# A change to a kernel

A Trainium2 kernel in raw Bass. Each change is traced through the code before it is run; then its result is given, and at the end why.

## The inputs

From the reference program:

~~~python
kernel_name = 'mk_flamingo_gated_d2_seqx_r8_112fb4'
~~~

The reference program's inputs, by name, type and shape:

~~~text
x: float32 [64, 64, 128]
ctx_1024: float32 [64, 64, 128]
g_xattn: float32 [2]
g_ffn: float32 [2]
L0_xattn_wq: float32 [128, 128]
L0_xattn_wk: float32 [128, 128]
L0_xattn_wv: float32 [128, 128]
L0_xattn_wo_w: float32 [128, 128]
L0_xattn_wo_b: float32 [128]
L0_ffn_gate_w: float32 [64, 128]
L0_ffn_gate_bias: float32 [64]
L0_ffn_Wg: float32 [64, 88, 128]
L0_ffn_Wu: float32 [64, 88, 128]
L0_ffn_Wd: float32 [64, 128, 88]
L0_ffn_Sg: float32 [176, 128]
L0_ffn_Su: float32 [176, 128]
L0_ffn_Sd: float32 [128, 176]
L1_xattn_W_q: float32 [128, 128]
L1_xattn_b_q: float32 [128]
L1_xattn_W_k: float32 [128, 128]
L1_xattn_b_k: float32 [128]
L1_xattn_W_v: float32 [128, 128]
L1_xattn_b_v: float32 [128]
L1_xattn_W_o: float32 [128, 128]
L1_xattn_b_o: float32 [128]
L1_ffn_Wg: float32 [128, 8]
L1_ffn_W1: float32 [8, 128, 512]
L1_ffn_b1: float32 [8, 512]
L1_ffn_W2: float32 [8, 512, 128]
L1_ffn_b2: float32 [8, 128]
~~~

## The kernel

This version passes the check below. Parts that the changes do not touch are left out, as marked.

~~~python
import numpy as np
from contextlib import ExitStack
import concourse.bass as bass
from concourse import mybir
ALU = mybir.AluOpType
ACT = mybir.ActivationFunctionType
AX = mybir.AxisListType
F32 = mybir.dt.float32
F32R = mybir.dt.float32r
BF16 = mybir.dt.bfloat16
I32 = mybir.dt.int32
U32 = mybir.dt.uint32
P = 128
BATCH, SEQ, D = 64, 64, 128
TOK = BATCH * SEQ
# ... lines 16 to 19 left out
GTOK = GB * SEQ
GROUPS = TOK // GTOK
LAGS = 6
STEPS = GROUPS + LAGS - 1
FULL = GROUPS + 2
STRIPS = 4
VW = HD + 1
E0, I0, TOPG0 = 64, 88, 4
RSCALE = 2.5
WROW = 2 * I0 + P
TILES = TOK // P
TOPK0 = 8
HALVES = 2
HGROUPS = GROUPS // HALVES
HTILES = TILES // HALVES
CAP = TOK // HALVES + P
BLOCKS = TOK // HALVES * TOPK0 // P + E0
DUMMIES = E0
HROWS = E0 * CAP + DUMMIES * P
ROWS = HALVES * HROWS
ROUND = 12582912.0
NB = 4
SHB = TILES // 2
HRTB = BLOCKS // NB
RTB = HALVES * HRTB
NBT = SHB + RTB
XR = 3
YR = 2
SHIFT_AT = HRTB + 4
PIECES = 4
SOONER = 11
EARLY_GROUPS = SOONER // 2
# ... lines 52 to 60 stand in the diff
ROUTED0 = E0 * I0
CHUNKS = ((ROUTED0 + SHARED) // P + 1, E1 * F1 // P)
CW = (3 * P, 2 * P)
# ... lines 64 to 78 left out
B_LE, B_LT, B_BASE, B_ROW, B_AT, B_OFF, B_SHIFT, B_END = 0, 128, 192, 320, 512, 896, 1024, 1152
# ... lines 80 to 98 left out
def spread_rows():
# ... lines 100 to 115 left out
    for h in range(HALVES):
        mine = slice(h * E1, (h + 1) * E1)
# ... lines 118 to 127 left out
def build(nc, A, out):
    x_dram = A["x"].rearrange("b s d -> (b s) d").rearrange("(t p) d -> p t d", p=P)
    out_dram = out.rearrange("b s d -> (b s) d").rearrange("(t p) d -> p t d", p=P)
    with ExitStack() as ctx:
        def sb(name, shape, dt=F32):
            return ctx.enter_context(nc.sbuf_tensor(name, shape, dt))
        def sem(name):
            return ctx.enter_context(nc.semaphore(name))
        bank = [ctx.enter_context(nc.psum_tensor(f"bank{i}", [P, 512], F32)) for i in range(8)]
        score = bank[0:4]
        w0, w1, w2, w3 = bank[4:8]
# ... lines 139 to 151 left out
        blk = sb("blk", [P, B_END])
        lei = sb("lei", [P, P], BF16)
        ones = sb("ones", [P, P], BF16)
        base = sb("base", [P, HALVES, E0], BF16)
        total = sb("total", [P, HALVES, E0], BF16)
        one = sb("one", [P, 2])
# ... lines 158 to 182 left out
        nblk = sb("nblk", [P, 4, HALVES])
        wtot = sb("wtot", [P, TILES])
        gates = sb("gates", [P, 4])
        tabT = sb("tails", [1, HALVES * E0], I32)
        nblkP = sb("nblkP", [E0, HALVES, P])
        shift_row = sb("shift_row", [P, HALVES, E0])
# ... lines 189 to 223 left out
        with nc.sbuf_tensor("arena", [P, 6144], F32) as arena:
# ... lines 225 to 234 left out
            hT = arena[:, 3968:4992].rearrange("p (u b n) -> p u b n", u=2, b=NB)
# ... lines 236 to 243 left out
        tabW, tabR = tabs[0:1, 0:HALVES * BLOCKS], tabs[0:1, 512:512 + HALVES * BLOCKS]
        work2 = sb("work2", [P, 2, 512])
# ... lines 246 to 259 left out
        rank = sb("rank", [P, 16])
# ... lines 261 to 281 left out
        b_xt, b_xtc, b_gu, b_act, b_h = sem("blk_xt"), sem("blk_xt_copied"), sem("blk_gate_up"), sem("blk_act"), sem("blk_hid")
        b_ht, b_htc, b_y, b_yc = sem("blk_ht"), sem("blk_ht_copied"), sem("blk_down"), sem("blk_y_copied")
        s_cnt, s_nb, s_tab = sem("blocks_summed"), sem("blocks_known"), sem("tables")
        s_mask, s_cum, s_rank, s_key, s_slot = sem("masked"), sem("summed"), sem("ranked"), sem("keyed"), sem("slotted")
        s_shift, s_wk, s_norm, s_comb = sem("keys_shifted"), sem("weights_picked"), sem("weights_scaled"), sem("combined")
# ... lines 287 to 308 left out
            return S
        layers = [layer_semaphores(0), layer_semaphores(1)]
# ... lines 311 to 316 stand in the diff
            _, values = nc.values_load_multi_w_load_instructions(
                table[:, at:at + n], engines=(eng.engine,), min_val=0, max_val=top,
                skip_runtime_bounds_check_because="the table holds clamped block numbers")
            return values
        def slots(step, steps):
            for j in range(steps):
                step(j, *has_group(j))
        @block.sync
        def _(sp):
# ... lines 326 to 331 left out
            def small(L, S):
                pre = f"L{L}_"
                if L == 0:
                    sp.dma_start(gates[:, 0:2], A["g_xattn"].rearrange("(a n) -> a n", a=1).to_broadcast([P, 2])).then_inc(S["others"], 16)
                    sp.dma_start(gates[:, 2:4], A["g_ffn"].rearrange("(a n) -> a n", a=1).to_broadcast([P, 2])).then_inc(S["others"], 16)
# ... lines 337 to 339 left out
                sp.dma_start(brow[:, 0, :], A[pre + "bo"].rearrange("(a n) -> a n", a=1).to_broadcast([P, P])).then_inc(S["others"], 16)
# ... lines 341 to 350 left out
            def load_piece(e, c, times, q, r, n):
                experts, chunks = slice(e, e + 16 * (times - 1) + 1, 16), slice(c, c + 11 * (times - 1) + 1, 11)
# ... lines 353 to 382 left out
            def zero_tails(first_tail, n):
                for at in registers(sp, tabT, first_tail, n, (ROWS - DUMMIES * P - P) * D):
                    sp.dma_start(flat[bass.ds(at, P * D)].rearrange("(p d) -> p d", d=D), zero[:].bitcast(I32)).then_inc(s_tail[first_tail // E0], 16)
            rows = {}
            def load_rows(m):
                if m >= XR:
                    sp.wait_ge(b_xt, SHB + m - XR + 1)
                rows[m] = registers(sp, tabR, m * NB, NB, (ROWS - P) * D)
                for b in range(NB):
                    sp.dma_start(xg[:, m % XR, b, :].bitcast(I32), flat[bass.ds(rows[m][b], P * D)].rearrange("(p d) -> p d", d=D)).then_inc(s_load[m % XR], 16)
# ... lines 393 to 395 left out
            sp.dma_start(blk[:], A["sel0"]).then_inc(s_spread, 16)
# ... lines 397 to 403 left out
            for h in range(HALVES):
                for i in range(DUMMIES):
                    at = h * HROWS + E0 * CAP + i * P
                    sp.dma_start(xs[at:at + P, :], zero[:].bitcast(I32)).then_inc(s_pad, 16)
# ... lines 408 to 426 stand in the diff
                    small(1, layers[1])
            load_mixture()
# ... lines 429 to 446 left out
        def _(pe):
            ident = cst[:, C_ID:C_ID + P]
            def attention(L):
# ... lines 450 to 458 left out
                def step(j, f, m, v, b, r, k, piece=""):
                    F, M, V, B, R, K = j, j - 1, j - 2, j - 3, j - 4, j - 5
                    EL = (E0, E1)[L]
                    def scores():
# ... lines 463 to 484 left out
                    def turn(u):
# ... lines 486 to 494 left out
                    def values(u):
# ... lines 496 to 500 left out
                        for pair in range(4):
                            h = u * 4 + pair % 2 * 2
                            at = pair // 2 * 8 * VW + (u % 2 * 4 + pair % 2 * 2) * VW
                            for b2 in range(2):
                                mm = pe.matmul(w2[b2 * SEQ:(b2 + 1) * SEQ, at:at + 2 * VW],
                                               work2[:, u % 2, pair * P + b2 * SEQ:pair * P + (b2 + 1) * SEQ],
                                               vm[:, V % 3, pair // 2 * 2 + b2, h:h + 2, :], start=True, stop=True,
                                               skip_group_check=True)
# ... lines 509 to 604 left out
                    if v: values(1); turn(2)
                    if m: shift(1)
                    if f: project_k()
                    if v: values(2); turn(3)
                    if m: shift(2)
                    if f: project_q()
# ... lines 611 to 617 stand in the diff
                    pe.wait_ge(l_cum, (h + 1) * HGROUPS)
                    return pe.matmul(w[0:E1, 0:1], total1[:, h, :], ones[:, 0:1], start=True, stop=True, skip_group_check=True)
                if part == 1:
                    pe.wait_ge(l_nb, h * 7 + 5)
                    pe.matmul(w[0:E1, 1:2], blk[0:E1, B_LE:B_LE + E1], nblk1[0:E1, 2, h:h + 1], start=True, stop=True, skip_group_check=True)
                    return pe.matmul(w[:, 128:128 + E1], nblkP1[:, h, :], blk[0:E1, B_LT:B_LT + E1], start=True, stop=True, skip_group_check=True)
# ... lines 624 to 651 stand in the diff
                    m = n - SHB
                    if m >= 0:
# ... lines 654 to 656 left out
                    for b in range(NB if m >= 0 else 2):
                        mm = pe.transpose(bank[n % 2][:, b * P:(b + 1) * P], xg[:, m % XR, b, :] if m >= 0 else xn2all[:, 2 * n + b, :], ident)
                    mm.then_inc(b_xt, 1)
# ... lines 660 to 675 stand in the diff
                            for b in range(2):
                                mm = pe.matmul(out[:, b * 2 * I0:(b + 1) * 2 * I0], xgT[:, n % 2, 2 * h + b, :],
                                               wflat[:, bass.ds(offsets[m][2 * h + b], 2 * I0)], start=True, stop=True, skip_group_check=True)
# ... lines 679 to 690 stand in the diff
                        mm = pe.transpose(bank[6][0:I0, b * P:(b + 1) * P], hm[:, n % 2, b, :], ident)
                    mm.then_inc(b_ht, 1)
                def down(n):
                    m = n - SHB
# ... lines 695 to 703 stand in the diff
                                           wflat[0:I0, bass.ds(offsets[m][b] + 2 * I0, P)], start=True, stop=True, skip_group_check=True)
                    mm.then_inc(b_y, 1)
# ... lines 706 to 708 left out
                for n in range(NBT + 1):
                    if n + 1 < NBT: gate_up(n + 1)
# ... lines 711 to 719 stand in the diff
                pe.wait_ge(l_tab, 3)
                pe.wait_ge(S["probs"], GROUPS * 4)
                pe.wait_ge(S["pt_copied"], GROUPS * 4)
                pe.wait_ge(S["o_done"], GROUPS * 2)
# ... lines 724 to 754 left out
                for i in range(NBLOCKS1):
# ... lines 756 to 765 left out
                    if i == 8: step(FULL + 1, *has_group(FULL + 1), "logits")
                    if i == 9: step(FULL + 1, *has_group(FULL + 1), "rank")
                    if i == 13: step(FULL + 2, *has_group(FULL + 2), "rank")
                    if i in (16, 20, 24):
                        if i == 16:
                            pe.wait_ge(S["lg_read"], GROUPS)
# ... lines 772 to 779 stand in the diff
            def attention(L):
                S = layers[L]
# ... lines 782 to 791 left out
                def step(j, f, m, v, b, r, k, piece=""):
                    F, M, V, B, R, K = j, j - 1, j - 2, j - 3, j - 4, j - 5
                    def mask_values():
                        act.wait_ge(S["vp"], F + 1)
# ... lines 796 to 888 left out
                    if v: copy_turned(3)
                    if m: exps(2)
# ... lines 891 to 899 stand in the diff
                        act.wait_ge(b_gu, 2 * (n - 1))
                    w = NB * P if n >= SHB else 2 * P
                    act.activation(xgT[:, n % 2, :, :].rearrange("p b n -> p (b n)")[:, 0:w], bank[n % 2][:, 0:w], ACT.Copy).then_inc(b_xtc, 1)
                def gate(n):
                    for h in range(2):
                        act.wait_ge(b_gu, 2 * n + h + 1)
                        act.activation(hs[:, n % 2, 2 * h:2 * h + 2, :],
                                       bank[2 + 2 * (n % 2) + h][:, 0:4 * I0].rearrange("p (b g i) -> p b g i", b=2, g=2)[:, :, 0, :],
                                       ACT.Silu).then_inc(b_act, 1)
                def keep_rows(m):
                    act.wait_ge(b_y, SHB + m + 1)
                    if m >= YR:
                        act.wait_ge(s_store[m % YR], m // YR * 16)
                    act.activation(yb[:, m % YR, :, :].rearrange("p b d -> p (b d)"), bank[7][:, :], ACT.Copy).then_inc(b_yc, 1)
                def store_rows(m):
                    act.wait_ge(b_yc, SHB + m + 1)
                    act.dma_start(ys[m * NB * P:(m + 1) * NB * P, :].rearrange("(b p) d -> p b d", p=P), yb[:, m % YR, :, :].bitcast(I32)).then_inc(s_store[m % YR], 16)
                copy_rows(0)
                gate(0)
                copy_rows(1)
                for n in range(NBT + 1):
                    if n + 1 < NBT: gate(n + 1)
# ... lines 922 to 927 stand in the diff
                    act.wait_ge(l_xt, m + 1)
                    if m > 1:
                        act.wait_ge(l_up, (m - 1) * NB)
                    act.activation(xgT1[:, m % 2, :, :].rearrange("p b n -> p (b n)"), bank[0][:, :], ACT.Copy).then_inc(l_xtc, 1)
# ... lines 932 to 943 left out
                for i in range(NBLOCKS1):
# ... lines 945 to 947 left out
                    if i == 1: step(FULL, *has_group(FULL), "logits")
                    if i == 3: step(FULL, *has_group(FULL), "exp")
                    if i == 5: step(FULL, *has_group(FULL), "norm")
                    if i == 7: step(FULL + 1, *has_group(FULL + 1), "turn")
                    if i == 8: step(FULL + 1, *has_group(FULL + 1), "logits")
                    if i == 9: step(FULL + 1, *has_group(FULL + 1), "exp")
# ... lines 954 to 961 stand in the diff
            dve.wait_ge(s_const, 16)
            dve.tensor_copy(idr[:], cst[:, C_ID:C_ID + P]).then_inc(s_setup, 1)
            dve.tensor_copy(idb[:], cst[:, C_ID:C_ID + P]).then_inc(s_setup, 1)
            dve.tensor_copy(band[:], cst[:, C_BAND:C_BAND + 64]).then_inc(s_setup, 1)
            dve.memset(ones[:], 1.0)
            dve.memset(one[:], 1.0)
# ... lines 968 to 970 left out
            def constants_spread():
                dve.wait_ge(s_spread, 32)
                dve.tensor_copy(lei[:], blk[:, B_LE:B_LE + P]).then_inc(s_setup, 1)
                dve.tensor_copy(base1[:].rearrange("p h e -> p (h e)"), blk1[:, K_BASE:K_AT])
                dve.tensor_copy(base[:].rearrange("p h e -> p (h e)"), blk[:, B_BASE:B_ROW]).then_inc(s_setup, 1)
            dve.tensor_copy(vm[:].rearrange("p a b h x -> p (a b h) x")[:, :, HD].rearrange("p (n t) -> p n t", t=2),
                            cst[:, C_JM:C_JM + 2].unsqueeze(1).to_broadcast([P, 3 * GB * HEADS // 2, 2]))
            def attention(L):
                S = layers[L]
                E = (E0, E1)[L]
                def split_row():
                    at = L * 9
                    for i in range(3):
                        dve.wait_ge(s_row, at + 2 * i + 1)
# ... lines 985 to 1012 left out
                    dve.scalar_tensor_tensor(nm[:, tiles], mv[:, tiles, 0], -1.0, rs[:, tiles], ALU.mult, ALU.mult).then_inc(S["neg"], 1)
                def part_stats(part):
                    norm_stats(part, PARTS[part][0], PARTS[part][1] - PARTS[part][0])
                def step(j, f, m, v, b, r, k, piece=""):
                    F, M, V, B, R, K = j, j - 1, j - 2, j - 3, j - 4, j - 5
# ... lines 1018 to 1044 left out
                    def residual():
# ... lines 1046 to 1049 left out
                        xt = x[:, B * GTOK:(B + 1) * GTOK]
                        dve.scalar_tensor_tensor(xt, w1[:, 0:GTOK], gates[:, L:L + 1], xt, ALU.mult, ALU.add).then_inc(S["resid"], 1)
# ... lines 1052 to 1064 left out
                    def score_one():
                        dve.wait_ge(S["lg_read"], R + 1)
                        if R:
                            dve.wait_ge(s_cum, R)
                        dve.tensor_scalar(sc[:], sg[:], 1.0, None, ALU.add).then_inc(S["sig"], 1)
                    def score_two():
                        dve.wait_ge(S["sig"], R * 4 + 1)
                        dve.reciprocal(sc[:], sc[:]).then_inc(S["sig"], 1)
                    def score_three():
                        dve.wait_ge(S["sig"], R * 4 + 2)
                        dve.tensor_tensor(choice[:].rearrange("p (t e) -> p t e", e=E0), sc[:].rearrange("p (t e) -> p t e", e=E0),
                                          brow[:, 1, 0:E0].unsqueeze(1).to_broadcast([P, 2, E0]), ALU.add).then_inc(S["sig"], 1)
                    def score_four():
                        dve.wait_ge(S["sig"], R * 4 + 3)
                        for g in range(16):
                            a = dve.max(gtop[:, g, :], choice[:, g * 8:(g + 1) * 8])
                        a.then_inc(S["sig"], 1)
                    def sum_groups():
                        dve.wait_ge(S["sig"], R * 4 + 4)
                        dve.tensor_tensor(gsum[:], gtop[:, :, 0], gtop[:, :, 1], ALU.add).then_inc(S["route"], 1)
# ... lines 1085 to 1091 left out
                    def ranks(n):
                        done = R * (5, 4)[L] + (1 - L)
                        d, e = cmp[:, 0, :], cmp[:, 1, :]
                        if n:
                            dve.wait_ge(S["route"], done + n)
                        if n == 0:
                            if L == 0:
                                dve.wait_ge(S["route"], done)
                            vals = (sg[:, 0:16] if L else gsum[:]).rearrange("p (t e) -> p t e", t=2)
                            a = dve.tensor_tensor(d.rearrange("p (t i j) -> p t i j", i=8, j=8), vals.unsqueeze(2).to_broadcast([P, 2, 8, 8]),
                                                  vals.unsqueeze(3).to_broadcast([P, 2, 8, 8]), ALU.subtract)
                        elif n == 1:
                            a = dve.scalar_tensor_tensor(e.rearrange("p (t n) -> p t n", t=2), d.rearrange("p (t n) -> p t n", t=2), 0.0,
                                                         cst[:, C_TRI:C_END].unsqueeze(1).to_broadcast([P, 2, 64]), ALU.is_equal, ALU.mult)
                        elif n == 2:
                            a = dve.scalar_tensor_tensor(d, d, 0.0, e, ALU.is_gt, ALU.add)
                        else:
                            a = dve.tensor_reduce(rank[:], d.rearrange("p (i j) -> p i j", j=8), AX.X, ALU.add)
                        a.then_inc(S["route"], 1)
                    def keep_groups():
                        dve.wait_ge(S["route"], R * 5 + 5)
                        dve.scalar_tensor_tensor(masked[:].rearrange("p (g e) -> p g e", e=8), rank[:].unsqueeze(2).to_broadcast([P, 16, 8]),
                                                 float(TOPG0), choice[:].rearrange("p (g e) -> p g e", e=8), ALU.is_lt, ALU.mult).then_inc(S["chain"], 1)
                    def pick_one():
                        dve.wait_ge(S["chain"], R * 3 + 1)
                        for t in range(2):
                            a = dve.max(top8[:, t, :], masked[:, t * E:(t + 1) * E])
                        a.then_inc(S["chain"], 1)
                    def pick_two():
                        dve.wait_ge(S["chain"], R * 3 + 2)
                        for t in range(2):
                            a = dve.match_replace(rest[:, t * E:(t + 1) * E], top8[:, t, :], masked[:, t * E:(t + 1) * E], MASKED)
                        a.then_inc(S["chain"], 1)
                    def pick_three():
                        dve.wait_ge(S["chain"], R * 3 + 3)
                        if R > 3:
                            dve.wait_ge(s_rank, R - 3)
                        dve.tensor_scalar(masks[:, R % 4, 0:2, :], rest[:].rearrange("p (t e) -> p t e", e=E0),
                                          MASKED * 0.5, None, ALU.is_lt).then_inc(s_mask, 1)
                        dve.scalar_tensor_tensor(wst[:, R * 2:R * 2 + 2, :].rearrange("p t e -> p (t e)"), rest[:], MASKED * 0.5, sc[:],
                                                 ALU.is_lt, ALU.mult)
                    def count_rows():
                        dve.wait_ge(s_mask, R + 1)
                        if R > 2:
                            dve.wait_ge(s_rank, R - 2)
                        half = R % HGROUPS == HGROUPS - 1
                        into = total[:, R // HGROUPS, :] if half else masks[:, (R + 1) % 4, 2, :]
                        with nc.allow_low_precision(reason="each sum is a whole number of at most 16"):
                            a = dve.tensor_reduce(into, masks[:, R % 4, :, :].rearrange("p t e -> p e t"), AX.X, ALU.add)
                        if half and R < GROUPS - 1:
                            a = dve.memset(masks[:, (R + 1) % 4, 2, :], 0.0)
                        a.then_inc(s_cum, 1)
# ... lines 1144 to 1181 left out
                    def slot_late_rows(n):
                        spots = picked[:, 2:4, :, :]
                        if n == 0:
# ... lines 1185 to 1191 left out
                            dve.tensor_tensor(spots, chosen[:, K * 2:K * 2 + 2, :, :],
                                              w1[:, 384:384 + 2 * E1].rearrange("p (t e) -> p t e", e=E1).unsqueeze(2).to_broadcast([P, 2, TOPK1, E1]),
                                              ALU.mult).then_inc(l_place, 1)
# ... lines 1195 to 1201 left out
                    def key_rows():
                        dve.wait_ge(s_rank, K + 1)
                        if K % HGROUPS == HGROUPS - 1:
                            tails = slice(K // HGROUPS * E0, (K // HGROUPS + 1) * E0)
                            dve.scalar_tensor_tensor(tabT[:, tails], w1[0:1, 0:E0], float(D), blk[0:1, B_OFF + tails.start:B_OFF + tails.stop],
                                                     ALU.mult, ALU.add).then_inc(s_tab, 1)
                        dve.tensor_tensor(key[:, K * 2:K * 2 + 2, :], w1[:, 384:512].rearrange("p (t e) -> p t e", e=E0),
                                          masks[:, K % 4, 0:2, :], ALU.mult).then_inc(s_key, 1)
                    def top_rows():
                        dve.wait_ge(s_key, K + 1)
                        for t in range(2):
                            a = dve.max(top8p[:, K * 2 + t, :], key[:, K * 2 + t, :])
                        a.then_inc(s_slot, 1)
                    def slot_rows():
                        dve.wait_ge(s_slot, K * 2 + 1)
                        dve.tensor_scalar(slot[:, K * 2:K * 2 + 2, :], top8p[:, K * 2:K * 2 + 2, :], -1.0, None, ALU.add).then_inc(s_slot, 1)
# ... lines 1218 to 1223 stand in the diff
                            for n in range(1, 6): choose(n)
                        if piece == "slots": slot_late_rows(0); slot_late_rows(1)
                        return
                    if L == 0:
                        if m: max_rows(0)
                        if r: score_one()
# ... lines 1230 to 1254 left out
                    else:
# ... lines 1256 to 1279 left out
                        if EARLY_GROUPS <= j + 1 < GROUPS: late_neg(j + 1)
                        for t in range(SOONER + 1, TILES):
                            if combined_at(t) == j: combine(t)
                if L == 0:
                    part_stats(0)
                    part_neg(0)
# ... lines 1286 to 1292 stand in the diff
                if part == 0:
                    n = [nblk1[0:E1, i, h:h + 1] for i in range(4)]
                    dve.tensor_scalar(n[0], w[0:E1, 0:1], P / 2 - 0.5, 1.0 / P, ALU.add, ALU.mult).then_inc(l_nb, 1)
                    dve.wait_ge(l_nb, at + 1)
                    dve.tensor_scalar(n[1], n[0], ROUND, None, ALU.add).then_inc(l_nb, 1)
                    dve.wait_ge(l_nb, at + 2)
                    dve.tensor_scalar(n[2], n[1], -ROUND, None, ALU.add).then_inc(l_nb, 1)
                    dve.wait_ge(l_nb, at + 3)
                    dve.tensor_copy(nblkP1[:, h, :], n[2].to_broadcast([E1, P])).then_inc(l_nb, 1)
                    dve.tensor_scalar(n[3], n[2], -float(P * D), float(CAP * D), ALU.mult, ALU.add).then_inc(l_nb, 1)
                elif part == 1:
                    dve.scalar_tensor_tensor(shift1[:, h, :], w[:, 128:128 + E1], float(P), blk1[:, K_SHIFT + h * E1:K_SHIFT + (h + 1) * E1],
                                             ALU.mult, ALU.add).then_inc(l_nb, 1)
                    dve.tensor_scalar(ends1[:, h, :], blk[0:E1, B_ROW:B_ROW + BLOCKS1], w[0:E1, 1:2], None, ALU.is_ge).then_inc(l_nb, 1)
                else:
                    mine = slice(h * BLOCKS1, (h + 1) * BLOCKS1)
# ... lines 1309 to 1337 stand in the diff
                        if h == 0 and n > 1:
                            dve.wait_ge(b_ht, n - 1)
                        dve.tensor_tensor(hm[:, n % 2, 2 * h:2 * h + 2, :], hs[:, n % 2, 2 * h:2 * h + 2, :],
                                          bank[2 + 2 * (n % 2) + h][:, 0:4 * I0].rearrange("p (b g i) -> p b g i", b=2, g=2)[:, :, 1, :],
                                          ALU.mult).then_inc(b_h, 1)
                def copy_hidden(n):
                    dve.wait_ge(b_ht, n + 1)
                    if n > 1:
                        dve.wait_ge(b_y, n - 1)
                    dve.tensor_copy(hT[0:I0, n % 2, :, :].rearrange("p b n -> p (b n)"), bank[6][0:I0, :]).then_inc(b_htc, 1)
# ... lines 1348 to 1358 stand in the diff
                                                 ALU.is_gt, ALU.mult).then_inc(s_shift, 1)
                        dve.wait_ge(s_shift, at + 1)
                        dve.tensor_tensor(moved, moved, mine, ALU.add).then_inc(s_shift, 1)
                    elif part < 3:
                        dve.wait_ge(s_shift, at + 2)
                        for t in range((part - 1) * HTILES // 2, part * HTILES // 2):
                            a = dve.max(top8y[:, t, :], moved[:, t, :])
                        if part == 2:
                            a.then_inc(s_shift, 1)
                    else:
                        dve.wait_ge(s_shift, at + 3)
                        dve.wait_ge(s_scat[h], HTILES * TOPK0 * 16)
                        dve.tensor_scalar(slot[:, tiles, :], top8y[:], -1.0, None, ALU.add).then_inc(s_shift, 1)
                def pick_weights(t):
# ... lines 1373 to 1375 left out
                    dve.tensor_tensor(found, key[:, t, :].unsqueeze(1).to_broadcast([P, TOPK0, E0]),
                                      top8p[:, t, :].unsqueeze(2).to_broadcast([P, TOPK0, E0]), ALU.is_equal).then_inc(s_wk, 1)
                    dve.wait_ge(s_wk, t * 3 + 1)
                    dve.tensor_tensor(found, found, wst[:, t, :].unsqueeze(1).to_broadcast([P, TOPK0, E0]), ALU.mult).then_inc(s_wk, 1)
                    dve.wait_ge(s_wk, t * 3 + 2)
                    dve.tensor_reduce(wk[:, t, :], found, AX.X, ALU.add).then_inc(s_wk, 1)
                def scale_weights(h):
                    tiles = slice(h * HTILES, (h + 1) * HTILES)
                    sums, mine = wtot[:, tiles], wk[:, tiles, :]
                    dve.wait_ge(s_wk, (h + 1) * HTILES * 3)
                    dve.tensor_reduce(sums, mine, AX.X, ALU.add).then_inc(s_norm, 1)
# ... lines 1387 to 1391 left out
                    dve.scalar_tensor_tensor(mine, mine, gscale[:, 0:1], sums.unsqueeze(2).to_broadcast([P, HTILES, TOPK0]),
                                             ALU.mult, ALU.mult).then_inc(s_norm, 1)
                hidden(0)
                for n in range(NBT + 1):
                    if n + 1 < NBT: hidden(n + 1)
                    if n < NBT: copy_hidden(n)
# ... lines 1398 to 1405 stand in the diff
                        shift_keys(1, m - SHIFT_AT)
                    if 0 <= m < HRTB and m % 3 < 2:
                        pick_weights(m // 3 * 2 + m % 3)
                    if m == HRTB // 2:
                        scale_weights(0)
                    if m == HRTB:
# ... lines 1412 to 1437 left out
                dve.scalar_tensor_tensor(nm[:, tiles], mv[:, tiles, 0], -1.0, rs[:, tiles], ALU.mult, ALU.mult).then_inc(S["neg"], 1)
# ... lines 1439 to 1441 left out
            def combine_part(t, part):
# ... lines 1443 to 1446 left out
                xt = x[:, t * P:(t + 1) * P]
# ... lines 1448 to 1451 left out
            def late_experts(step):
# ... lines 1453 to 1471 left out
                def place_rows(h, part):
                    mine = slice(h * HTILES, (h + 1) * HTILES)
# ... lines 1474 to 1489 left out
                def combine(t):
                    dve.wait_ge(s_gath[t % 4], ((HTILES // 4 + rounds(t % 4)) * TOPK0 + (t // 4 + 1) * TOPK1) * 16)
                    xt = x[:, t * P:(t + 1) * P]
                    for k in range(TOPK1):
                        if k:
                            dve.wait_ge(l_comb, t * TOPK1 + k)
                        dve.scalar_tensor_tensor(xt, yg1[:, t % 4 * TOPK1 + k, :], wk1[:, t, k:k + 1], xt, ALU.mult, ALU.add).then_inc(l_comb, 1)
                for i in range(3):
                    copy_weights(i)
                for i in range(NBLOCKS1):
# ... lines 1500 to 1512 left out
                    if i == 14: step(FULL + 2, *has_group(FULL + 2), "slots")
# ... lines 1514 to 1516 left out
                    if i >= BLOCKS1 + 6 and i % 2 == 0 and (i - BLOCKS1 - 6) // 2 < HTILES:
                        combine((i - BLOCKS1 - 6) // 2)
# ... lines 1519 to 1526 stand in the diff
            def scatter(i):
                g, t, k = i // (2 * TOPK0), i // TOPK0, i % TOPK0
                if i % (2 * TOPK0) == 0:
                    pool.wait_ge(s_slot, g * 2 + 2)
                pool.indirect_dma_start(xs, bass.IndirectOffsetOnAxis(ap=slot[:, t, k:k + 1], axis=0),
                                        xn2all[:, t, :].bitcast(I32), None).then_inc(s_scat[g // HGROUPS], 16)
            def gather(i):
                t, k = i // TOPK0, i % TOPK0
                h = t // HTILES
                if i == 0:
# ... lines 1537 to 1543 stand in the diff
                if k == 0 and t - h * HTILES >= ring:
                    pool.wait_ge(s_comb, (t - ring + 1) * TOPK0)
                elif k == 0 and t - HTILES >= LATE_RING - 4:
# ... lines 1547 to 1556 left out
            def gather_late(i):
# ... lines 1558 to 1561 left out
                if i % (HTILES * TOPK1) == 0:
                    pool.wait_ge(l_place, GROUPS + (h + 1) * 4)
# ... lines 1564 to 1625 left out
def kernel(**inputs):
    import concourse.bacc as _bacc
    from concourse.bass_utils import run_bass_kernel_spmd as _run
    I = {k: np.asarray(v) for k, v in inputs.items()}
# ... lines 1630 to 1653 left out
    w2 = I["L1_ffn_W2"].reshape(CHUNKS[1], P, D).transpose(1, 0, 2)
# ... lines 1655 to 1666 left out
~~~

## The check

Each version is built for the chip and then run in the instruction-level simulator with its race detector on. The run must end, and the outputs must be finite and agree with the reference within bounds. A version can fail by a data race, a semaphore race, a deadlock, NaN or inf, wrong values, a read of memory that it has not written, or a refusal by the build. The simulator fills memory that was never written with NaN and refuses most reads of bytes that still belong to an earlier tile.

## Change 1, to the kernel above

~~~diff
--- before.py
+++ after.py
@@ -52,9 +52,9 @@
 LATE_RING = 7
 COMBINE_AT = [HRTB + 7 + t * 11 // 3 for t in range(SOONER)]
 FILL_GATHERS = (7, 7, 8)
-TABLES_AT = 0
+TABLES_AT = (6, 18)
 LATER = 5
-FIRST_SHIFT = 8
+FIRST_SHIFT = 12
 EARLY = 5
 E1, F1 = 8, 512
 SHARED = 176
@@ -311,6 +311,8 @@
         block = ctx.enter_context(nc.Block())
         def late_stats_at(g):
             return g - 4 if g < HGROUPS else g - 1
+        def table_part(n):
+            return [(h, n - TABLES_AT[h]) for h in range(HALVES) if 0 <= n - TABLES_AT[h] < 4]
         def has_group(j):
             return [0 <= j - lag < GROUPS for lag in range(LAGS)]
         def registers(eng, table, at, n, top):
@@ -408,19 +410,26 @@
                 for i in range(E1):
                     at = h * HROWS1 + E1 * CAP + i * P
                     sp.dma_start(xs1[at:at + P, :], zero[:].bitcast(I32)).then_inc(s_pad, 16)
-            for h in range(HALVES):
-                sp.wait_ge(s_tab, h + 1)
-                for e in range(0, E0, 4):
-                    zero_tails(h * E0 + e, 4)
+            sp.wait_ge(s_tab, 1)
+            for e in range(0, E0, 4):
+                zero_tails(e, 4)
             sp.wait_ge(s_pad, HALVES * (DUMMIES + E1) * 16)
             sp.wait_ge(s_tail[0], E0 * 16)
             sp.wait_ge(s_scat[0], HTILES * TOPK0 * 16)
-            sp.wait_ge(s_tab, 4)
+            sp.wait_ge(layers[0]["vp"], GROUPS)
+            sp.wait_ge(layers[0]["qp"], GROUPS)
+            sp.wait_ge(s_tab, 3)
             for m in range(RTB):
                 if m == HRTB:
                     sp.wait_ge(s_tail[1], E0 * 16)
                     sp.wait_ge(s_scat[1], HTILES * TOPK0 * 16)
+                    sp.wait_ge(s_tab, 6)
                 load_rows(m)
+                if m == 4:
+                    sp.wait_ge(s_tab, 4)
+                if 4 <= m < 4 + E0 // 8:
+                    for e in (0, 4):
+                        zero_tails(E0 + (m - 4) * 8 + e, 4)
                 if m == HRTB // 2:
                     sp.wait_ge(s_slot, GROUPS * 2)
                     first_weights(1, layers[1])
@@ -611,7 +620,7 @@
                     if k: rank_rows()
                     if v: values(3)
                     if m: shift(3)
-                slots(step, FULL if L else STEPS)
+                slots(step, FULL)
                 return step
             def late_tables(h, part, w):
                 if part == 0:
@@ -624,28 +633,28 @@
                 pe.wait_ge(l_nb, h * 7 + 7)
                 pe.matmul(w[0:1, 192:192 + BLOCKS1], one[0:E1, 0:1], ends1[:, h, :], start=True, stop=True, skip_group_check=True)
                 return pe.matmul(w[0:1, 256:256 + BLOCKS1], nblk1[0:E1, 3, h:h + 1], ends1[:, h, :], start=True, stop=True, skip_group_check=True)
-            def block_tables(part):
+            def block_tables(h, part):
+                mine = slice(h * BLOCKS, (h + 1) * BLOCKS)
                 if part == 0:
-                    pe.wait_ge(s_cum, GROUPS)
-                    pe.wait_ge(s_key, GROUPS)
-                    for h in range(HALVES):
-                        mm = pe.matmul(w2[0:E0, h:h + 1], total[:, h, :], ones[:, 0:1], start=True, stop=True, skip_group_check=True)
+                    pe.wait_ge(s_cum, (h + 1) * HGROUPS)
+                    mm = pe.matmul(w2[0:E0, h:h + 1], total[:, h, :], ones[:, 0:1], start=True, stop=True, skip_group_check=True)
                 elif part == 1:
-                    pe.wait_ge(s_nb, 4 + HALVES)
-                    pe.matmul(w2[0:E0, 4:4 + HALVES], blk[0:E0, B_LE:B_LE + E0], nblk[0:E0, 2, :], start=True, stop=True, skip_group_check=True)
-                    for h in range(HALVES):
-                        mm = pe.matmul(w2[:, 128 + h * E0:128 + (h + 1) * E0], nblkP[:, h, :], blk[0:E0, B_LT:B_BASE], start=True, stop=True, skip_group_check=True)
+                    pe.wait_ge(s_nb, h * 6 + 5)
+                    pe.matmul(w2[0:E0, 4 + h:5 + h], blk[0:E0, B_LE:B_LE + E0], nblk[0:E0, 2, h:h + 1], start=True, stop=True, skip_group_check=True)
+                    mm = pe.matmul(w2[:, 128 + h * E0:128 + (h + 1) * E0], nblkP[:, h, :], blk[0:E0, B_LT:B_BASE], start=True, stop=True, skip_group_check=True)
                 elif part == 2:
-                    pe.wait_ge(s_nb, 4 + 2 * HALVES)
-                    mm = pe.matmul(w2[0:1, 0:HALVES * BLOCKS], one[0:E0, 0:1], work2[0:E0, 0, 0:HALVES * BLOCKS], start=True, stop=True, skip_group_check=True)
+                    pe.wait_ge(s_nb, h * 6 + 6)
+                    mm = pe.matmul(w2[0:1, mine], one[0:E0, 0:1], work2[0:E0, 0, mine], start=True, stop=True, skip_group_check=True)
                 else:
-                    pe.wait_ge(s_tab, HALVES + 1)
-                    for h in range(HALVES):
-                        mm = pe.matmul(w2[0:1, h * BLOCKS:(h + 1) * BLOCKS], nblk[0:E0, 3, h:h + 1], work2[0:E0, 0, h * BLOCKS:(h + 1) * BLOCKS],
-                                       start=True, stop=True, skip_group_check=True)
+                    pe.wait_ge(s_tab, (2, 5)[h])
+                    mm = pe.matmul(w2[0:1, mine], nblk[0:E0, 3, h:h + 1], work2[0:E0, 0, mine], start=True, stop=True, skip_group_check=True)
                 mm.then_inc(s_cnt, 1)
-            def experts():
+            def experts(step):
+                S = layers[0]
                 pe.wait_ge(s_wexp, N_EXP)
+                pe.wait_ge(S["probs"], GROUPS * 4)
+                pe.wait_ge(S["pt_copied"], GROUPS * 4)
+                pe.wait_ge(S["o_done"], GROUPS * 2)
                 ident = cst[:, C_ID:C_ID + P]
                 offsets = {}
                 def turn_rows(n):
@@ -660,16 +669,19 @@
                 def gate_up(n):
                     m = n - SHB
                     pe.wait_ge(b_xtc, n + 1)
-                    if m == 0:
-                        pe.wait_ge(s_tab, HALVES + 1)
+                    if m in (0, HRTB):
+                        pe.wait_ge(s_tab, (2, 5)[m // HRTB])
                     if m >= 0:
                         offsets[m] = registers(pe, tabW, m * NB, NB, (E0 - 1) * WROW)
-                    if n == 1:
+                    if n == SHB + 1:
                         pe.wait_ge(s_key, GROUPS)
+                        pe.wait_ge(b_yc, SHB)
                     for h in range(2):
-                        if n > 1:
+                        if 0 < n <= SHB:
+                            pe.wait_ge(b_h, 2 * (n - 1) + h + 1)
+                        elif n > SHB + 1:
                             pe.wait_ge(b_h, 2 * (n - 2) + h + 1)
-                        out = bank[2 + 2 * (n % 2) + h]
+                        out = bank[(2 + 2 * (n % 2) if m >= 0 else 2) + h]
                         if m < 0:
                             mm = pe.matmul(out[:, 0:4 * I0], xgT[:, n % 2, h, :], wexp[:, E0:E0 + 2, 0:2 * I0], start=True, stop=True)
                         else:
@@ -679,12 +691,8 @@
                         mm.then_inc(b_gu, 1)
                 def turn_hidden(n):
                     pe.wait_ge(b_h, 2 * n + 2)
-                    if n == TABLES_AT + 1:
-                        pe.wait_ge(s_nb, 1)
-                    if n == TABLES_AT + 2:
-                        pe.wait_ge(s_nb, 4 + 2 * HALVES)
-                    if TABLES_AT + 3 <= n < TABLES_AT + 5:
-                        pe.wait_ge(s_tab, n - TABLES_AT)
+                    for h, part in table_part(n - 1):
+                        pe.wait_ge((s_nb, s_nb, s_tab, s_tab)[part], h * 6 + (1, 6)[part] if part < 2 else (part, 3 + part)[h])
                     if n:
                         pe.wait_ge(b_htc, n)
                     for b in range(NB):
@@ -695,9 +703,11 @@
                     pe.wait_ge(b_htc, n + 1)
                     if n:
                         pe.wait_ge(b_yc, n)
+                    if m == 0:
+                        pe.wait_ge(S["lg_read"], GROUPS)
                     for b in range(NB):
                         if m < 0:
-                            mm = pe.matmul(bank[7][:, b // 2 * P:(b // 2 + 1) * P], hT[0:I0, n % 2, b, :],
+                            mm = pe.matmul(bank[4][:, b // 2 * P:(b // 2 + 1) * P], hT[0:I0, n % 2, b, :],
                                            wexp[0:I0, E0 + b % 2, 2 * I0:WROW], start=b % 2 == 0, stop=b % 2 == 1, skip_group_check=True)
                         else:
                             mm = pe.matmul(bank[7][:, b * P:(b + 1) * P], hT[0:I0, n % 2, b, :],
@@ -711,9 +721,15 @@
                     if n + 2 < NBT: turn_rows(n + 2)
                     if n < NBT: turn_hidden(n)
                     if n: down(n - 1)
-                    if TABLES_AT <= n < TABLES_AT + 4:
+                    for h, part in table_part(n):
                         pe.wait_ge(b_htc, n + 1)
-                        block_tables(n - TABLES_AT)
+                        block_tables(h, part)
+                    if n == 0: step(FULL, *has_group(FULL), "attn"); step(FULL, *has_group(FULL), "turn")
+                    if n == 1: step(FULL, *has_group(FULL), "out"); step(FULL, *has_group(FULL), "logits")
+                    if n == 3: step(FULL, *has_group(FULL), "rank")
+                    if n == 5: step(FULL + 1, *has_group(FULL + 1), "turn"); step(FULL + 1, *has_group(FULL + 1), "rank")
+                    if n == 6: step(FULL + 1, *has_group(FULL + 1), "logits")
+                    if n == 10: step(FULL + 2, *has_group(FULL + 2), "rank")
             def late_experts(step):
                 S = layers[1]
                 pe.wait_ge(s_ffw, N_MIX)
@@ -772,8 +788,7 @@
                         late_tables(1, i // 4 - 4, bank[7]).then_inc(l_sum, 1)
                 down(NBLOCKS1 - 2)
                 down(NBLOCKS1 - 1)
-            attention(0)
-            experts()
+            experts(attention(0))
             late_experts(attention(1))
         @block.scalar
         def _(act):
@@ -891,9 +906,9 @@
                     if f and L == 0: mask_keys()
                     if b: norm2_apply()
                     if m: exps(3)
-                slots(step, FULL if L else STEPS)
+                slots(step, FULL)
                 return step
-            def experts():
+            def experts(step):
                 def copy_rows(n):
                     act.wait_ge(b_xt, n + 1)
                     if n > 1:
@@ -922,6 +937,11 @@
                     if n + 2 < NBT: copy_rows(n + 2)
                     if n > SHB: keep_rows(n - 1 - SHB)
                     if n > SHB + 1: store_rows(n - SHB - 2)
+                    if n == 0: step(FULL, *has_group(FULL), "attn"); step(FULL, *has_group(FULL), "turn")
+                    if n == 1: step(FULL, *has_group(FULL), "logits")
+                    if n == 4: step(FULL, *has_group(FULL), "norm")
+                    if n == 5: step(FULL + 1, *has_group(FULL + 1), "turn")
+                    if n == 6: step(FULL + 1, *has_group(FULL + 1), "logits")
                 store_rows(RTB - 1)
             def late_experts(step):
                 def copy_rows(m):
@@ -954,8 +974,7 @@
                     if i % NB == 1 and m + 1 < RT1: copy_rows(m + 1)
                     if i % NB == 3 and m: store_rows(m - 1)
                 store_rows(RT1 - 1)
-            attention(0)
-            experts()
+            experts(attention(0))
             late_experts(attention(1))
         @block.vector
         def _(dve):
@@ -1218,6 +1237,10 @@
                     if piece:
                         if piece == "resid": residual()
                         if piece == "neg": norm2_neg()
+                        if piece == "scores": score_one(); score_two(); score_three(); score_four(); sum_groups()
+                        if piece == "ranks": ranks(0); ranks(1); ranks(2); ranks(3); keep_groups()
+                        if piece == "picks": pick_one(); pick_two(); pick_three(); count_rows()
+                        if piece == "keys": key_rows(); top_rows(); slot_rows()
                         if piece == "logits": score_logits()
                         if piece == "choose": ranks(0); ranks(1); ranks(2); ranks(3); choose(0); count_late_rows()
                         if piece == "weights":
@@ -1286,7 +1309,7 @@
                     part_stats(1)
                     constants_spread()
                     part_neg(1)
-                slots(step, FULL if L else STEPS)
+                slots(step, FULL)
                 return step
             def late_tables(h, part, w):
                 at = h * 7
@@ -1309,29 +1332,28 @@
                     dve.tensor_scalar(tabW1[:, mine], w[0:1, 192:192 + BLOCKS1], float(E1 - 1), float(W1ROW), ALU.min, ALU.mult).then_inc(l_tab, 1)
                     dve.scalar_tensor_tensor(tabR1[:, mine], blk1[0:1, K_AT + mine.start:K_AT + mine.stop], float(P * D), w[0:1, 256:256 + BLOCKS1],
                                              ALU.mult, ALU.add).then_inc(l_tab, 1)
-            def block_tables(part):
-                dve.wait_ge(s_cnt, part + 1)
+            def block_tables(h, part):
+                one_half, mine, ours = slice(h, h + 1), slice(h * BLOCKS, (h + 1) * BLOCKS), slice(h * E0, (h + 1) * E0)
+                at = h * 6
+                dve.wait_ge(s_cnt, h * 4 + part + 1)
                 if part == 0:
-                    dve.tensor_scalar(nblk[0:E0, 0, :], w2[0:E0, 0:HALVES], P / 2 - 0.5, 1.0 / P, ALU.add, ALU.mult).then_inc(s_nb, 1)
-                    dve.wait_ge(s_nb, 1)
-                    dve.tensor_scalar(nblk[0:E0, 1, :], nblk[0:E0, 0, :], ROUND, None, ALU.add).then_inc(s_nb, 1)
-                    dve.wait_ge(s_nb, 2)
-                    dve.tensor_scalar(nblk[0:E0, 2, :], nblk[0:E0, 1, :], -ROUND, None, ALU.add).then_inc(s_nb, 1)
-                    dve.wait_ge(s_nb, 3)
-                    for h in range(HALVES):
-                        dve.tensor_copy(nblkP[:, h, :], nblk[0:E0, 2, h:h + 1].to_broadcast([E0, P])).then_inc(s_nb, 1)
-                    dve.tensor_scalar(nblk[0:E0, 3, :], nblk[0:E0, 2, :], -float(P * D), float(CAP * D), ALU.mult, ALU.add).then_inc(s_nb, 1)
+                    dve.tensor_scalar(nblk[0:E0, 0, one_half], w2[0:E0, one_half], P / 2 - 0.5, 1.0 / P, ALU.add, ALU.mult).then_inc(s_nb, 1)
+                    dve.wait_ge(s_nb, at + 1)
+                    dve.tensor_scalar(nblk[0:E0, 1, one_half], nblk[0:E0, 0, one_half], ROUND, None, ALU.add).then_inc(s_nb, 1)
+                    dve.wait_ge(s_nb, at + 2)
+                    dve.tensor_scalar(nblk[0:E0, 2, one_half], nblk[0:E0, 1, one_half], -ROUND, None, ALU.add).then_inc(s_nb, 1)
+                    dve.wait_ge(s_nb, at + 3)
+                    dve.tensor_copy(nblkP[:, h, :], nblk[0:E0, 2, one_half].to_broadcast([E0, P])).then_inc(s_nb, 1)
+                    dve.tensor_scalar(nblk[0:E0, 3, one_half], nblk[0:E0, 2, one_half], -float(P * D), float(CAP * D), ALU.mult, ALU.add).then_inc(s_nb, 1)
                 elif part == 1:
-                    dve.scalar_tensor_tensor(shift_row[:].rearrange("p h e -> p (h e)"), w2[:, 128:128 + HALVES * E0], float(P), blk[:, B_SHIFT:B_END],
+                    dve.scalar_tensor_tensor(shift_row[:, h, :], w2[:, 128 + h * E0:128 + (h + 1) * E0], float(P), blk[:, B_SHIFT + ours.start:B_SHIFT + ours.stop],
                                              ALU.mult, ALU.add).then_inc(s_shift, 1)
-                    for h in range(HALVES):
-                        dve.tensor_scalar(work2[0:E0, 0, h * BLOCKS:(h + 1) * BLOCKS], blk[0:E0, B_ROW:B_AT], w2[0:E0, 4 + h:5 + h], None,
-                                          ALU.is_ge).then_inc(s_nb, 1)
+                    dve.tensor_scalar(work2[0:E0, 0, mine], blk[0:E0, B_ROW:B_AT], w2[0:E0, 4 + h:5 + h], None, ALU.is_ge).then_inc(s_nb, 1)
                 elif part == 2:
-                    dve.tensor_scalar(tabW, w2[0:1, 0:HALVES * BLOCKS], float(E0 - 1), float(WROW), ALU.min, ALU.mult).then_inc(s_tab, 1)
+                    dve.tensor_scalar(tabW[:, mine], w2[0:1, mine], float(E0 - 1), float(WROW), ALU.min, ALU.mult).then_inc(s_tab, 1)
                 else:
-                    dve.scalar_tensor_tensor(tabR, blk[0:1, B_AT:B_OFF], float(P * D), w2[0:1, 0:HALVES * BLOCKS], ALU.mult, ALU.add).then_inc(s_tab, 1)
-            def experts():
+                    dve.scalar_tensor_tensor(tabR[:, mine], blk[0:1, B_AT + mine.start:B_AT + mine.stop], float(P * D), w2[0:1, mine], ALU.mult, ALU.add).then_inc(s_tab, 1)
+            def experts(step):
                 def hidden(n):
                     for h in range(2):
                         dve.wait_ge(b_act, 2 * n + h + 1)
@@ -1348,11 +1370,11 @@
                 def add_shared(n):
                     dve.wait_ge(b_y, n + 1)
                     xt = x[:, n * 2 * P:(n + 1) * 2 * P]
-                    dve.scalar_tensor_tensor(xt, bank[7][:, 0:2 * P], gates[:, 2:3], xt, ALU.mult, ALU.add).then_inc(b_yc, 1)
+                    dve.scalar_tensor_tensor(xt, bank[4][:, 0:2 * P], gates[:, 2:3], xt, ALU.mult, ALU.add).then_inc(b_yc, 1)
                 def shift_keys(h, part):
                     tiles = slice(h * HTILES, (h + 1) * HTILES)
                     mine, moved = key[:, tiles, :], work2[:].rearrange("p a n -> p (a n)").rearrange("p (t e) -> p t e", e=E0)
-                    at = 1 + h * 4
+                    at = 1 + h * 5
                     if part == 0:
                         dve.wait_ge(s_shift, at)
                         dve.scalar_tensor_tensor(moved, mine, 0.0, shift_row[:, h, :].unsqueeze(1).to_broadcast([P, HTILES, E0]),
@@ -1398,8 +1420,17 @@
                     m = n - SHB
                     if 0 < n <= SHB:
                         add_shared(n - 1)
-                    if TABLES_AT <= n < TABLES_AT + 4:
-                        block_tables(n - TABLES_AT)
+                    for h, part in table_part(n):
+                        block_tables(h, part)
+                    if n == 1: step(FULL, *has_group(FULL), "resid")
+                    if n == 2: step(FULL, *has_group(FULL), "scores")
+                    if n == 3: step(FULL, *has_group(FULL), "ranks"); step(FULL, *has_group(FULL), "neg")
+                    if n == 4: step(FULL, *has_group(FULL), "keys"); step(FULL, *has_group(FULL), "picks")
+                    if n == 6: step(FULL + 1, *has_group(FULL + 1), "keys")
+                    if n == 7: step(FULL + 1, *has_group(FULL + 1), "scores")
+                    if n == 8: step(FULL + 1, *has_group(FULL + 1), "ranks")
+                    if n == 9: step(FULL + 1, *has_group(FULL + 1), "picks")
+                    if n == 11: step(FULL + 2, *has_group(FULL + 2), "keys")
                     if FIRST_SHIFT <= n < FIRST_SHIFT + 4:
                         shift_keys(0, n - FIRST_SHIFT)
                     if SHIFT_AT <= m < SHIFT_AT + 4:
@@ -1519,8 +1550,7 @@
                 for t in range(HTILES, TILES):
                     combine(t)
                 dve.wait_ge(l_comb, TILES * TOPK1)
-            attention(0)
-            experts()
+            experts(attention(0))
             late_experts(attention(1))
         @block.gpsimd
         def _(pool):
@@ -1537,7 +1567,7 @@
                     pool.wait_ge(s_scat[0], HTILES * TOPK0 * 16)
                     pool.wait_ge(s_scat[1], HTILES * TOPK0 * 16)
                 if i % (HTILES * TOPK0) == 0:
-                    pool.wait_ge(s_shift, 1 + 4 * (h + 1))
+                    pool.wait_ge(s_shift, 5 * (h + 1))
                     for u in range(YR):
                         pool.wait_ge(s_store[u], STORED[h][u])
                 ring = LATE_RING if h else 4
~~~

### Trace

1. Diff by hunk.
- Constants: `TABLES_AT` becomes a pair (6, 18); `FIRST_SHIFT` goes from 8 to 12.
- `table_part(n)` yields (half, part) pairs.
- SP: tails of half 1 move into the `load_rows` loop; new waits on `vp`, `qp` and `s_tab` 3, 4 and 6.
- PE: `slots` stops at `FULL`; `block_tables` works per half on `w2` (bank 6).
- PE `experts(step)`: three waits move to its head; the shared gate/up uses banks 2 and 3 only; shared `down` moves from bank 7 to bank 4; `gate_up` gets new waits; pieces of steps FULL to FULL+2 are interleaved.
- ACT: `slots` stops at `FULL`; its own pieces are interleaved.
- DVE: new pieces "scores", "ranks", "picks", "keys"; tables per half; `add_shared` reads bank 4; the `shift_keys` base becomes `1 + h * 5`.
- Pool: the gather wait becomes `s_shift` 5 * (h + 1).

2. Numbers. TOK = 4096, TILES = 32, HTILES = 16, SHB = 16. A group has two tiles (`masks[:, R % 4, 0:2, :]`), so GROUPS = 16 and HGROUPS = 8. BLOCKS = 2048 * 8 / 128 + 64 = 192, HRTB = 48, RTB = 96, NBT = 112. FULL = 18: step 18 has B = 15, R = 14, K = 13; step 19 has R = 15, K = 14; step 20 has K = 15. Together with `slots` 0 to 17 this covers the old 21 steps.

3. `s_tab` order. Do the waits match the increments? DVE's `key_rows` raises it at K = 7 (1). Half 0 parts 2 and 3 at n = 8 and 9 give 2 and 3. K = 15 at n = 11 gives 4. Half 1 parts 2 and 3 at n = 20 and 21 give 5 and 6. PE waits (2, 5) for part 3, `turn_hidden` waits (2, 5) and (3, 6), and SP waits 1, 3, 4, 6. All agree and come from a single engine.

4. `s_nb`. Per half: three `tensor_scalar`, one `tensor_copy`, one `tensor_scalar` into `nblk[0:E0, 3, one_half]`, then one in part 1, six in all. PE part 1 waits h * 6 + 5 and part 2 waits h * 6 + 6. `turn_hidden` waits h * 6 + 1 and h * 6 + 6. These agree.

5. `s_shift`. Half 0's table gives 1 at n = 7; `shift_keys(0)` at n = 12 to 15 gives 2 to 5. Half 1's table gives 6 at n = 19; `shift_keys(1)` at m = 52 and on starts from at = 6 and ends at 10. Pool waits 5 and 10. Could `work2` be overwritten early? PE reads its half-0 mask in part 3 at n = 9, and DVE's part 3 waits `s_cnt` 4 before n = 12 overwrites it. Half 1's mask is written at n = 19, after the `dve.max` of n = 13 and 14, which part 3 awaits by `s_shift` at + 3. It closes.

6. Late routing order. PE "rank" for K = 13 at n = 3 precedes DVE "keys" at n = 4. K = 14 at PE n = 5 needs masks from DVE "picks" at n = 4. K = 15 at PE n = 10 follows DVE "picks" at n = 9, and DVE keys it at n = 11. No cycle shows in the printed lines; the bodies of "attn", "turn" and "out" are left out.

7. Shared gate/up for 0 < n <= 16: `pe.wait_ge(b_h, 2 * (n - 1) + h + 1)`. For n = 1, h = 0 it needs `b_h` 1, from `hidden(0)`, which DVE runs ahead of its loop after `b_act` 1, from ACT's `gate(0)` before its loop. For n = 16 it needs 31 and 32, from `hidden(15)`, issued in DVE's iteration 14; PE issues `gate_up(16)` in iteration 15. It closes.

8. The added wait for banks 4 and 5: `if n == SHB + 1: pe.wait_ge(s_key, GROUPS)` and `pe.wait_ge(b_yc, SHB)`. It stands in `gate_up(17)` and asks for `b_yc` >= 16. In which PE iteration is it issued, and who supplies the sixteenth increment?
- PE's loop: `if n + 1 < NBT: gate_up(n + 1)`, then `turn_rows(n + 2)`, `turn_hidden(n)`, then `if n: down(n - 1)`. So `gate_up(17)` comes first in iteration 16, and `down(15)` comes last in that same iteration.
- `b_y` is raised once per `down` (`mm.then_inc(b_y, 1)`). Before iteration 16, PE has issued `down(0)` to `down(14)`: `b_y` can reach 15.
- `b_yc` rises in `add_shared(n)` after `dve.wait_ge(b_y, n + 1)`. `add_shared(14)` needs 15 and passes, making `b_yc` 15. `add_shared(15)` needs `b_y` 16, which only `down(15)` gives.
- Could ACT supply it? `keep_rows(0)` raises `b_yc`, but first waits `b_y` >= SHB + 0 + 1 = 17. It cannot.

9. Could the order differ from what is printed? The loop head and its `gate_up` line are immediately followed by the hunk at old line 711, `turn_rows`, `turn_hidden`, `down`, with no gap. The waits stand on PE's own instruction stream, where the sequencer does not reach `down(15)` past an unmet wait; the reordering that the Trainium skill's TensorE page grants concerns LDWEIGHTS pulled ahead of in-flight MATMULs, and those MATMULs stay in program order. So PE waits for `b_yc` 16, `add_shared(15)` needs `b_y` 16, and PE's `down(15)` stands behind the wait. The wait of the version before, at `n == 1`, named only `s_key`, and its `down(n)` waits `b_yc` n, satisfied by the previous block; the closed loop is new.

10. Other places, briefly. Bank 7: `down(16)` waits `lg_read` GROUPS, and old shared use of it is gone. SP's `zero_tails` for half 1 runs at m = 4 to 11, eight experts each, 64 in all, before the `s_tail[1]` wait at m = 48. Bank 4's use by the left-out late pieces cannot be judged.

11. Weighing. The counts of `s_tab`, `s_nb` and `s_shift` hold. The wait in `gate_up(17)` cannot be met on any schedule, since its last increment depends on a matmul later in the same queue. A race among left-out lines would only be possible. The forecast is that PE and DVE stop for ever at the seventeenth block and the run does not end.

Verdict before the run: it deadlocks (chance of passing: 3 in 100).

### Result

The version failed with a data race.

~~~text
PsumBankConflict: PSUM bank conflict (core 0): Activation READ(bank5) and the earlier PE WRITE(bank5) both use PSUM bank 5, partitions 0-31, and nothing orders them: the earlier instruction is PE instruction #1512 and engine Activation is only synchronized with PE instructions through #1504.
Prior Instruction I-5774 :  PE Matmult out=[dt.float32@bank5_set+128:[[512, 128], [1, 128]]] in=[dt.float32@cst_set:[[390, 128], [1, 128]], dt.float32@arena_set+5504:[[6144, 128], [1, 128]]] start_tensor_calc=True stop_tensor_calc=True is_transpose=True tile_size=(128, 128) tile_position=(0, 0)  update:S[at0]++1
Current Instruction I-19100 : ACT Activation wait:S[blk_gate_up]>=4 out=[dt.float32@arena_set+3088:[[6144, 128], [1, 176]]] in=[dt.float32@bank5_set:[[512, 128], [176, 2], [1, 88]], 0, 1, 0] func=ActivationFunctionType.Silu  update:S[blk_act]++1
~~~

## Trying a fix

ACT's wait for `blk_gate_up` >= 4 is `gate(1)`, h = 1, whose Silu reads `bank[2 + 2 * (n % 2) + h]`, bank 5. The change made `gate_up` write shared blocks to banks 2 and 3 only, yet `gate` and DVE's `hidden` still alternate. PE instruction #1512, a transpose, uses bank 5, while `b_gu` 4 orders ACT only through #1504. Both readers must follow PE's choice. Using banks 4 and 5 again would meet the late pieces.

Bank 4 hides a second slip, found in step 8. Reordering PE alone fails, because DVE's `hidden(17)` also stands before `add_shared(15)`. Putting only shared block 15 in bank 7, its `lg_read` wait moved with it, lets `gate_up(17)` ask for `b_yc` 15.

~~~diff
--- before.py
+++ after.py
@@ -676,5 +676,5 @@
                     if n == SHB + 1:
                         pe.wait_ge(s_key, GROUPS)
-                        pe.wait_ge(b_yc, SHB)
+                        pe.wait_ge(b_yc, SHB - 1)
                     for h in range(2):
                         if 0 < n <= SHB:
@@ -704,9 +704,9 @@
                     if n:
                         pe.wait_ge(b_yc, n)
-                    if m == 0:
+                    if m == -1:
                         pe.wait_ge(S["lg_read"], GROUPS)
                     for b in range(NB):
                         if m < 0:
-                            mm = pe.matmul(bank[4][:, b // 2 * P:(b // 2 + 1) * P], hT[0:I0, n % 2, b, :],
+                            mm = pe.matmul(bank[7 if m == -1 else 4][:, b // 2 * P:(b // 2 + 1) * P], hT[0:I0, n % 2, b, :],
                                            wexp[0:I0, E0 + b % 2, 2 * I0:WROW], start=b % 2 == 0, stop=b % 2 == 1, skip_group_check=True)
                         else:
@@ -920,5 +920,5 @@
                         act.wait_ge(b_gu, 2 * n + h + 1)
                         act.activation(hs[:, n % 2, 2 * h:2 * h + 2, :],
-                                       bank[2 + 2 * (n % 2) + h][:, 0:4 * I0].rearrange("p (b g i) -> p b g i", b=2, g=2)[:, :, 0, :],
+                                       bank[(2 + 2 * (n % 2) if n >= SHB else 2) + h][:, 0:4 * I0].rearrange("p (b g i) -> p b g i", b=2, g=2)[:, :, 0, :],
                                        ACT.Silu).then_inc(b_act, 1)
                 def keep_rows(m):
@@ -1361,5 +1361,5 @@
                             dve.wait_ge(b_ht, n - 1)
                         dve.tensor_tensor(hm[:, n % 2, 2 * h:2 * h + 2, :], hs[:, n % 2, 2 * h:2 * h + 2, :],
-                                          bank[2 + 2 * (n % 2) + h][:, 0:4 * I0].rearrange("p (b g i) -> p b g i", b=2, g=2)[:, :, 1, :],
+                                          bank[(2 + 2 * (n % 2) if n >= SHB else 2) + h][:, 0:4 * I0].rearrange("p (b g i) -> p b g i", b=2, g=2)[:, :, 1, :],
                                           ALU.mult).then_inc(b_h, 1)
                 def copy_hidden(n):
@@ -1371,5 +1371,5 @@
                     dve.wait_ge(b_y, n + 1)
                     xt = x[:, n * 2 * P:(n + 1) * 2 * P]
-                    dve.scalar_tensor_tensor(xt, bank[4][:, 0:2 * P], gates[:, 2:3], xt, ALU.mult, ALU.add).then_inc(b_yc, 1)
+                    dve.scalar_tensor_tensor(xt, bank[7 if n == SHB - 1 else 4][:, 0:2 * P], gates[:, 2:3], xt, ALU.mult, ALU.add).then_inc(b_yc, 1)
                 def shift_keys(h, part):
                     tiles = slice(h * HTILES, (h + 1) * HTILES)
~~~

Writer and readers now name the same banks for every block. `gate_up(17)` needs `b_yc` 15, which `down(14)` and `add_shared(14)` supply one iteration earlier. `down(15)` uses bank 7 after `lg_read` 16, and `down(16)` waits for `b_yc` 16 before writing there. The banks and buffers of the left-out "attn", "turn" and "out" pieces remain the main risk, since the first race stopped the run early. The counts favour a pass. Chance of passing: 72 in 100.

The patched version passed the check.

The run confirms the patch as a whole in the simulator; it was not run on a chip. It cures both faults: readers and writer agree on banks, and the wait in `gate_up(17)` can be met. No hunk was tested alone. Little is given up: shared block 15 uses bank 7 instead of bank 4, and the `lg_read` wait comes one block sooner. That banks 4 and 5 "would meet the late pieces" partly guesses at left-out lines.

## Why change 1 failed

Two rules bear on the change; the first decides the failure that was reported. A consumer must read the bank that its producer wrote; a semaphore count says when a block is ready, not where it lies. Before the change, writer, ACT and DVE shared one bank formula, so each `b_gu` count covered the bank that was read.

The second rule is that a wait may not ask for an increment that needs work behind that wait, on its own queue or through another engine's. Before the change, shared `down` wrote bank 7, so `gate_up(17)` needed no `b_yc` wait.

The Trainium skill's PSUM page says that a TensorE write and a ScalarE read on one bank and quadrant together raise `PSUM_COLLISION`. A chip would be harmed: even without overlap, ACT and DVE would take gate/up values from banks that hold something else.

The trace in hindsight. Step 7 stopped short. Its semaphore counts are right, but it closed without evaluating the banks that the readers use. The unchanged ACT line `bank[2 + 2 * (n % 2) + h][:, 0:4 * I0]` and its DVE twin were printed; at n = 1 they give banks 4 and 5 against the writer's 2 and 3.

Steps 8 and 9 found a real second fault, which the patched version also mends. The wait was not reached in the run, because the race at block 1 came first; step 11 ranked it as first met and looked for a race only among left-out lines, though the faulty readers are printed.

Step 10 left bank 4 to the left-out lines and missed a point in print: PE issued `down(15)`, which wrote bank 4, after `gate_up(17)`, whose output at h = 0 is also bank 4 (2 + 2 + 0 = 4). Lowering the wait to 15 alone would have ended the deadlock, but no printed wait would have held `down(15)` until block 17's gate/up had been read; the patched version therefore also moves `down(15)` to bank 7. In step 1, the three waits at the head of PE's `experts` are added by the diff, not moved; this has no part in the fault.

To carry over. When a change moves a producer to other PSUM banks, evaluate the bank expression of every consumer, changed or not, for each kind of block: even and odd, and on both sides of every block number at which either expression changes. Matching semaphore counts do not replace this check.
